# A change to a kernel

A Trainium2 kernel in Tile for eight cores. Each change is traced through the code before it is run; then its result is given, and at the end why.

## The inputs

From the reference program:

~~~python
kernel_name = 'mk_xattn_ffn_d1_seqx_r8_694b48'
~~~

The reference program's inputs, by name, type and shape, before any split over the cores:

~~~text
x: bfloat16 [8, 256, 128]
ctx_2048: bfloat16 [8, 512, 256]
L0_xattn_w_qkv: bfloat16 [384, 128]
L0_xattn_w_proj: bfloat16 [128, 128]
L0_xattn_b_proj: bfloat16 [128]
L0_ffn_conf_w: bfloat16 [8, 128]
L0_ffn_conf_b: bfloat16 [8]
L0_ffn_gate_w: bfloat16 [8, 512, 128]
L0_ffn_up_w: bfloat16 [8, 512, 128]
L0_ffn_down_w: bfloat16 [8, 128, 512]
L0_ffn_wealth: bfloat16 [8]
~~~

## The kernel

This version passes the check below.

~~~python
from concourse import mybir
from concourse.masks import make_identity
F32 = mybir.dt.float32
BF = mybir.dt.bfloat16
ACT = mybir.ActivationFunctionType
ALU = mybir.AluOpType
AX = mybir.AxisListType
GROUPS = [list(range(8))]
def input_shard_spec():
    d = ("core_a", "core_b", "hbm")
    return {
        "x": (d, None, None),
        "ctx_2048": (d, None, None),
        "L0_ffn_gate_w": (d, None, None),
        "L0_ffn_up_w": (d, None, None),
        "L0_ffn_down_w": (d, None, None),
    }
def kernel(tc, ins, outs):
    nc = tc.nc
    out = outs[0]
    x, ctx = ins["x"], ins["ctx_2048"]
    with (
        tc.sbuf_pool(name="const", bufs=1) as cp,
        tc.sbuf_pool(name="work", bufs=3) as wp,
        tc.sbuf_pool(name="pexp", bufs=4) as pp,
        tc.psum_pool(name="psS", bufs=2) as psS,
        tc.psum_pool(name="psA", bufs=2) as psA,
    ):
        x_sb = cp.tile([128, 2, 128], BF, name="x_sb")
        nc.sync.dma_start(out=x_sb[:], in_=x[0].rearrange("(t p) c -> p t c", p=128))
        wq_sb = cp.tile([128, 3, 128], BF, name="wq_sb")
        nc.scalar.dma_start(out=wq_sb[:], in_=ins["L0_xattn_w_qkv"][:, :].rearrange("(t p) c -> p t c", p=128))
        ctx_sb = cp.tile([128, 4, 256], BF, name="ctx_sb")
        nc.sync.dma_start(out=ctx_sb[:], in_=ctx[0].rearrange("(t p) c -> p t c", p=128))
        gw_sb = cp.tile([128, 4, 128], BF, name="gw_sb")
        uw_sb = cp.tile([128, 4, 128], BF, name="uw_sb")
        dw_sb = cp.tile([128, 512], BF, name="dw_sb")
        nc.sync.dma_start(out=gw_sb[:], in_=ins["L0_ffn_gate_w"][0].rearrange("(t p) c -> p t c", p=128))
        nc.scalar.dma_start(out=uw_sb[:], in_=ins["L0_ffn_up_w"][0].rearrange("(t p) c -> p t c", p=128))
        nc.sync.dma_start(out=dw_sb[:], in_=ins["L0_ffn_down_w"][0])
        wp_sb = cp.tile([128, 128], BF, name="wp_sb")
        nc.scalar.dma_start(out=wp_sb[:], in_=ins["L0_xattn_w_proj"][:, :])
        cw_sb = cp.tile([8, 128], BF, name="cw_sb")
        nc.sync.dma_start(out=cw_sb[:], in_=ins["L0_ffn_conf_w"][:, :])
        bp_sb = cp.tile([128, 128], BF, name="bp_sb")
        nc.sync.dma_start(out=bp_sb[:], in_=ins["L0_xattn_b_proj"][:].partition_broadcast(128))
        cb_sb = cp.tile([128, 8], BF, name="cb_sb")
        nc.sync.dma_start(out=cb_sb[:], in_=ins["L0_ffn_conf_b"][:].partition_broadcast(128))
        we_sb = cp.tile([128, 8], BF, name="we_sb")
        nc.sync.dma_start(out=we_sb[:], in_=ins["L0_ffn_wealth"][:].partition_broadcast(128))
        ident = cp.tile([128, 128], BF, name="ident")
        make_identity(nc, ident[:])
        neghalf = cp.tile([128, 2], F32, name="neghalf")
        nc.gpsimd.memset(neghalf[:], -0.5)
        maskf = cp.tile([128, 16, 128], BF, name="maskf")
        msk = cp.tile([128, 16], F32, name="msk")
        nc.vector.tensor_reduce(out=msk[:], in_=ident[:].rearrange("p (h d) -> p h d", d=8), axis=AX.X, op=ALU.add)
        nc.vector.tensor_copy(out=maskf[:], in_=msk[:].unsqueeze(2).to_broadcast([128, 16, 128]))
        vx = cp.tile([128, 6, 16, 9], BF, name="vx")
        nc.gpsimd.memset(vx[:], 1.0)
        iota8 = cp.tile([128, 8], F32, name="iota8")
        nc.gpsimd.iota(iota8[:], pattern=[[1, 8]], base=0, channel_multiplier=0, allow_small_or_imprecise_dtypes=True)
        nc.gpsimd.tensor_copy(out=vx[:, 0:4, :, 0:8], in_=ctx_sb[:, :, 128:256].rearrange("p t (h d) -> p t h d", d=8))
        def layernorm(src, dst, ntile, tag):
            st = wp.tile([128, ntile, 6], F32, name="st", tag="st" + tag)
            mv = wp.tile([128, ntile, 2], F32, name="mv", tag="mv" + tag)
            for t in range(ntile):
                nc.vector.bn_stats(out=st[:, t, :], in_=src[:, t, :])
            for t in range(ntile):
                nc.vector.bn_aggr(out=mv[:, t, :], in_=st[:, t, :])
            ve = wp.tile([128, ntile], F32, name="ve", tag="ve" + tag)
            nc.gpsimd.tensor_scalar(out=ve[:], in0=mv[:, :, 1], scalar1=1e-5, scalar2=None, op0=ALU.add)
            rs = wp.tile([128, ntile], F32, name="rs", tag="rs" + tag)
            nc.gpsimd.tensor_tensor(out=rs[:], in0=ve[:], in1=neghalf[:, 0:ntile], op=ALU.pow)
            for t in range(ntile):
                nc.vector.tensor_scalar(out=dst[:, t, :], in0=src[:, t, :], scalar1=mv[:, t, 0:1], scalar2=rs[:, t:t + 1], op0=ALU.subtract, op1=ALU.mult)
        xn = cp.tile([128, 2, 128], BF, name="xn")
        layernorm(x_sb, xn, 2, "a")
        wqT = cp.tile([128, 3, 128], BF, name="wqT")
        ps = psA.tile([128, 3, 128], BF, name="pst", tag="a")
        for t in range(3):
            nc.tensor.transpose(ps[:, t, :], wq_sb[:, t, :], ident[:])
        nc.scalar.copy(out=wqT[:], in_=ps[:])
        kT = cp.tile([128, 768], BF, name="kT")
        ps = psA.tile([128, 4, 128], BF, name="pst", tag="a")
        for t in range(4):
            nc.tensor.transpose(ps[:, t, :], ctx_sb[:, t, 0:128], ident[:])
        nc.scalar.copy(out=kT[:, 0:512], in_=ps[:].rearrange("p a b -> p (a b)"))
        xnT = cp.tile([128, 256], BF, name="xnT")
        ps = psA.tile([128, 2, 128], BF, name="pst", tag="a")
        for t in range(2):
            nc.tensor.transpose(ps[:, t, :], xn[:, t, :], ident[:])
        nc.vector.tensor_copy(out=xnT[:], in_=ps[:].rearrange("p a b -> p (a b)"))
        qk = psA.tile([128, 2, 256], F32, name="qk", tag="a")
        nc.tensor.matmul(qk[:, 0, :], wqT[:, 0, :], xnT[:], start=True, stop=True)
        nc.tensor.matmul(qk[:, 1, :], wqT[:, 1, :], xnT[:], start=True, stop=True)
        qT = cp.tile([128, 256], BF, name="qT")
        nc.vector.tensor_copy(out=qT[:], in_=qk[:, 0, :])
        nc.vector.tensor_copy(out=kT[:, 512:768], in_=qk[:, 1, :])
        vs = psA.tile([128, 2, 128], F32, name="vs", tag="a")
        for t in range(2):
            nc.tensor.matmul(vs[:, t, :], xnT[:, t * 128:(t + 1) * 128], wqT[:, 2, :], start=True, stop=True)
        nc.vector.tensor_copy(out=vx[:, 4:6, :, 0:8], in_=vs[:].rearrange("p t (h d) -> p t h d", d=8))
        qblk = cp.tile([128, 2, 16, 128], BF, name="qblk")
        for t in range(2):
            for hq in range(4):
                nc.vector.tensor_tensor(
                    out=qblk[:, t, hq * 4:hq * 4 + 4, :],
                    in0=qT[:, t * 128:(t + 1) * 128].unsqueeze(1).to_broadcast([128, 4, 128]),
                    in1=maskf[:, hq * 4:hq * 4 + 4, :], op=ALU.mult)
        wT = cp.tile([128, 12, 128], BF, name="wT")
        wall = cp.tile([128, 8, 12, 128], BF, name="wall")
        for j, srcw in enumerate((gw_sb, uw_sb, dw_sb)):
            ps = psA.tile([128, 4, 128], BF, name="pst", tag="a")
            for t in range(4):
                s = srcw[:, t, :] if j < 2 else srcw[:, t * 128:(t + 1) * 128]
                nc.tensor.transpose(ps[:, t, :], s, ident[:])
            nc.vector.tensor_copy(out=wT[:, j * 4:j * 4 + 4, :], in_=ps[:])
        with tc.collective(replica_groups=GROUPS, shared_outs=[wall[:]], sems=1) as cc:
            cc.remote_dma_broadcast_einops(
                wall[:].rearrange("p r a b -> p r (a b)"), wT[:].rearrange("p a b -> p (a b)"), remote_sem=cc.sems[0], repeat="R p f -> S p R f")
            cc.wait_inc(cc.sems[0], 16, acquire=[wall[:]])
        wpT = cp.tile([128, 128], BF, name="wpT")
        cwT = cp.tile([128, 8], BF, name="cwT")
        ps = psA.tile([128, 2, 128], BF, name="pst", tag="a")
        nc.tensor.transpose(ps[:, 0, :], wp_sb[:], ident[:])
        nc.tensor.transpose(ps[:, 1, 0:8], cw_sb[:], ident[0:8, 0:8])
        nc.vector.tensor_copy(out=wpT[:], in_=ps[:, 0, :])
        nc.vector.tensor_copy(out=cwT[:], in_=ps[:, 1, 0:8])
        xb = cp.tile([128, 2, 128], F32, name="xb")
        for t in range(2):
            nc.gpsimd.tensor_tensor(out=xb[:, t, :], in0=x_sb[:, t, :], in1=bp_sb[:], op=ALU.add)
        SC = 8 ** -0.5
        x1 = cp.tile([128, 2, 128], F32, name="x1")
        x2 = cp.tile([128, 2, 128], BF, name="x2")
        x2T = cp.tile([128, 256], BF, name="x2T")
        comb = cp.tile([128, 2, 8], F32, name="comb")
        def s_unit(t, j):
            sp = psS.tile([128, 3, 512], F32, name="sp", tag="s")
            for b in range(3):
                u = 3 * j + b
                kt, hq = u // 4, u % 4
                nc.tensor.matmul(sp[:, b, :], kT[:, kt * 128:(kt + 1) * 128],
                                 qblk[:, t, hq * 4:hq * 4 + 4, :].rearrange("p a b -> p (a b)"), start=True, stop=True)
            pe = pp.tile([128, 3, 4, 128], BF, name="pe", tag="pe")
            nc.scalar.activation(out=pe[:].rearrange("p a b c -> p a (b c)"), in_=sp[:], func=ACT.Exp, scale=SC)
            return pe
        def pv_unit(o, pe, j):
            for b in range(3):
                u = 3 * j + b
                kt, hq = u // 4, u % 4
                for hh in range(4):
                    h = hq * 4 + hh
                    nc.tensor.matmul(o[:, h, :], pe[:, b, hh, :], vx[:, kt, h, :],
                                     start=(u == 0 and hh == 0), stop=(kt == 5), skip_group_check=True)
        for t in range(2):
            o = psA.tile([128, 16, 9], F32, name="o", tag="a")
            prev = None
            for j in range(8):
                pe = s_unit(t, j)
                if prev is not None:
                    pv_unit(o, prev, j - 1)
                prev = pe
            pv_unit(o, prev, 7)
            rd = wp.tile([128, 16], F32, name="rd")
            nc.vector.reciprocal(out=rd[:], in_=o[:, :, 8])
            a = wp.tile([128, 16, 8], BF, name="a")
            nc.vector.tensor_tensor(out=a[:], in0=o[:, :, 0:8], in1=rd[:].unsqueeze(2).to_broadcast([128, 16, 8]), op=ALU.mult)
            ps = psA.tile([128, 128], BF, name="pst", tag="a")
            nc.tensor.transpose(ps[:], a[:].rearrange("p h d -> p (h d)"), ident[:])
            aT = wp.tile([128, 128], BF, name="aT")
            nc.vector.tensor_copy(out=aT[:], in_=ps[:])
            pj = psA.tile([128, 128], F32, name="pj", tag="a")
            nc.tensor.matmul(pj[:], aT[:], wpT[:], start=True, stop=True)
            nc.vector.tensor_tensor(out=x1[:, t, :], in0=pj[:], in1=xb[:, t, :], op=ALU.add)
            layernorm(x1[:, t:t + 1, :], x2[:, t:t + 1, :], 1, "b")
            ps = psA.tile([128, 128], BF, name="pst", tag="a")
            nc.tensor.transpose(ps[:], x2[:, t, :], ident[:])
            nc.vector.tensor_copy(out=x2T[:, t * 128:(t + 1) * 128], in_=ps[:])
            lg = psA.tile([128, 8], F32, name="lg", tag="a")
            nc.tensor.matmul(lg[:], x2T[:, t * 128:(t + 1) * 128], cwT[:], start=True, stop=True)
            z = wp.tile([128, 8], F32, name="z")
            nc.vector.tensor_tensor(out=z[:], in0=lg[:], in1=cb_sb[:], op=ALU.add)
            nc.scalar.activation(out=z[:], in_=z[:], func=ACT.Exp, scale=-1.0)
            nc.vector.tensor_scalar(out=z[:], in0=z[:], scalar1=1.0, scalar2=None, op0=ALU.add)
            nc.vector.reciprocal(out=z[:], in_=z[:])
            nc.vector.tensor_tensor(out=z[:], in0=z[:], in1=we_sb[:], op=ALU.mult)
            m8 = wp.tile([128, 8], F32, name="m8")
            i8 = wp.tile([128, 8], mybir.dt.uint32, name="i8")
            nc.vector.max_with_indices(m8[:], i8[:], z[:])
            idf = wp.tile([128, 2], F32, name="idf")
            nc.vector.tensor_copy(out=idf[:], in_=i8[:, 0:2])
            e2 = wp.tile([128, 1], F32, name="e2")
            nc.vector.tensor_tensor(out=e2[:], in0=m8[:, 1:2], in1=m8[:, 0:1], op=ALU.subtract)
            nc.scalar.activation(out=e2[:], in_=e2[:], func=ACT.Exp)
            w12 = wp.tile([128, 2], F32, name="w12")
            nc.vector.tensor_scalar(out=w12[:, 0:1], in0=e2[:], scalar1=1.0, scalar2=None, op0=ALU.add)
            nc.vector.reciprocal(out=w12[:, 0:1], in_=w12[:, 0:1])
            nc.vector.tensor_tensor(out=w12[:, 1:2], in0=e2[:], in1=w12[:, 0:1], op=ALU.mult)
            c0 = wp.tile([128, 8], F32, name="c0")
            nc.vector.tensor_scalar(out=c0[:], in0=iota8[:], scalar1=idf[:, 0:1], scalar2=w12[:, 0:1], op0=ALU.is_equal, op1=ALU.mult)
            c1 = wp.tile([128, 8], F32, name="c1")
            nc.vector.tensor_scalar(out=c1[:], in0=iota8[:], scalar1=idf[:, 1:2], scalar2=w12[:, 1:2], op0=ALU.is_equal, op1=ALU.mult)
            nc.vector.tensor_tensor(out=comb[:, t, :], in0=c0[:], in1=c1[:], op=ALU.add)
        ob = cp.tile([128, 2, 128], BF, name="ob")
        for t in range(2):
            for e in range(8):
                gu = psS.tile([128, 3, 4, 128], F32, name="gu", tag="s")
                for half in range(2):
                    for c in range(4):
                        nc.tensor.matmul(gu[:, half, c, :], wall[:, e, half * 4 + c, :], x2T[:, t * 128:(t + 1) * 128], start=True, stop=True)
                sil = wp.tile([128, 4, 128], BF, name="sil")
                nc.scalar.activation(out=sil[:], in_=gu[:, 0], func=ACT.Silu)
                hh = wp.tile([128, 4, 128], BF, name="hh")
                nc.vector.tensor_tensor(out=hh[:], in0=gu[:, 1], in1=sil[:], op=ALU.mult)
                dn = psA.tile([128, 128], F32, name="dn", tag="a")
                for c in range(4):
                    nc.tensor.matmul(dn[:], hh[:, c, :], wall[:, e, 8 + c, :], start=(c == 0), stop=(c == 3))
                nc.vector.scalar_tensor_tensor(
                    out=(x1 if e < 7 else ob)[:, t, :], in0=dn[:], scalar=comb[:, t, e:e + 1], in1=x1[:, t, :], op0=ALU.mult, op1=ALU.add)
        every = cp.tile([128, 8, 256], BF, name="every")
        with tc.collective(replica_groups=GROUPS, shared_outs=[every[:]], sems=1) as cc:
            cc.remote_dma_broadcast_einops(every[:], ob[:].rearrange("p a b -> p (a b)"), remote_sem=cc.sems[0], repeat="R p f -> S p R f")
            cc.wait_inc(cc.sems[0], 16, acquire=[every[:]])
        nc.sync.dma_start(out=out[:, :, :].rearrange("b (t p) c -> p b t c", p=128), in_=every[:].rearrange("p b (t c) -> p b t c", t=2))
~~~

## The check

Each version is built for the chip and then run in the instruction-level simulator with its race detector on. The run must end, and the outputs must be finite and agree with the reference within bounds. A version can fail by a data race, a semaphore race, a deadlock, NaN or inf, wrong values, a read of memory that it has not written, or a refusal by the build. The simulator fills memory that was never written with NaN and refuses most reads of bytes that still belong to an earlier tile. Tile gives a tile its slot at its first write; tiles of one tag take their slots in the order in which the code first writes them, while other ready work may be reordered; a deadlock over slots is found when the kernel is built.

## Change 1, to the kernel above

~~~diff
--- before.py
+++ after.py
@@ -19,27 +19,29 @@
     nc = tc.nc
     out = outs[0]
     x, ctx = ins["x"], ins["ctx_2048"]
+    NI = 2
     with (
         tc.sbuf_pool(name="const", bufs=1) as cp,
         tc.sbuf_pool(name="work", bufs=3) as wp,
-        tc.sbuf_pool(name="pexp", bufs=4) as pp,
-        tc.psum_pool(name="psS", bufs=2) as psS,
+        tc.sbuf_pool(name="pexp", bufs=5) as pp,
+        tc.psum_pool(name="psS", bufs=3) as psS,
         tc.psum_pool(name="psA", bufs=2) as psA,
     ):
         x_sb = cp.tile([128, 2, 128], BF, name="x_sb")
-        nc.sync.dma_start(out=x_sb[:], in_=x[0].rearrange("(t p) c -> p t c", p=128))
+        for t in range(2):
+            nc.sync.dma_start(out=x_sb[:, t, :], in_=x[0, t * 128:(t + 1) * 128, :])
         wq_sb = cp.tile([128, 3, 128], BF, name="wq_sb")
         nc.scalar.dma_start(out=wq_sb[:], in_=ins["L0_xattn_w_qkv"][:, :].rearrange("(t p) c -> p t c", p=128))
         ctx_sb = cp.tile([128, 4, 256], BF, name="ctx_sb")
-        nc.sync.dma_start(out=ctx_sb[:], in_=ctx[0].rearrange("(t p) c -> p t c", p=128))
+        nc.scalar.dma_start(out=ctx_sb[:], in_=ctx[0].rearrange("(t p) c -> p t c", p=128))
         gw_sb = cp.tile([128, 4, 128], BF, name="gw_sb")
         uw_sb = cp.tile([128, 4, 128], BF, name="uw_sb")
         dw_sb = cp.tile([128, 512], BF, name="dw_sb")
         nc.sync.dma_start(out=gw_sb[:], in_=ins["L0_ffn_gate_w"][0].rearrange("(t p) c -> p t c", p=128))
-        nc.scalar.dma_start(out=uw_sb[:], in_=ins["L0_ffn_up_w"][0].rearrange("(t p) c -> p t c", p=128))
+        nc.sync.dma_start(out=uw_sb[:], in_=ins["L0_ffn_up_w"][0].rearrange("(t p) c -> p t c", p=128))
         nc.sync.dma_start(out=dw_sb[:], in_=ins["L0_ffn_down_w"][0])
         wp_sb = cp.tile([128, 128], BF, name="wp_sb")
-        nc.scalar.dma_start(out=wp_sb[:], in_=ins["L0_xattn_w_proj"][:, :])
+        nc.sync.dma_start(out=wp_sb[:], in_=ins["L0_xattn_w_proj"][:, :])
         cw_sb = cp.tile([8, 128], BF, name="cw_sb")
         nc.sync.dma_start(out=cw_sb[:], in_=ins["L0_ffn_conf_w"][:, :])
         bp_sb = cp.tile([128, 128], BF, name="bp_sb")
@@ -50,174 +52,258 @@
         nc.sync.dma_start(out=we_sb[:], in_=ins["L0_ffn_wealth"][:].partition_broadcast(128))
         ident = cp.tile([128, 128], BF, name="ident")
         make_identity(nc, ident[:])
-        neghalf = cp.tile([128, 2], F32, name="neghalf")
+        neghalf = cp.tile([128, 1], F32, name="neghalf")
         nc.gpsimd.memset(neghalf[:], -0.5)
         maskf = cp.tile([128, 16, 128], BF, name="maskf")
         msk = cp.tile([128, 16], F32, name="msk")
         nc.vector.tensor_reduce(out=msk[:], in_=ident[:].rearrange("p (h d) -> p h d", d=8), axis=AX.X, op=ALU.add)
         nc.vector.tensor_copy(out=maskf[:], in_=msk[:].unsqueeze(2).to_broadcast([128, 16, 128]))
         vx = cp.tile([128, 6, 16, 9], BF, name="vx")
-        nc.gpsimd.memset(vx[:], 1.0)
+        nc.gpsimd.memset(vx[:, :, :, 8:9], 1.0)
         iota8 = cp.tile([128, 8], F32, name="iota8")
         nc.gpsimd.iota(iota8[:], pattern=[[1, 8]], base=0, channel_multiplier=0, allow_small_or_imprecise_dtypes=True)
-        nc.gpsimd.tensor_copy(out=vx[:, 0:4, :, 0:8], in_=ctx_sb[:, :, 128:256].rearrange("p t (h d) -> p t h d", d=8))
-        def layernorm(src, dst, ntile, tag):
-            st = wp.tile([128, ntile, 6], F32, name="st", tag="st" + tag)
-            mv = wp.tile([128, ntile, 2], F32, name="mv", tag="mv" + tag)
-            for t in range(ntile):
-                nc.vector.bn_stats(out=st[:, t, :], in_=src[:, t, :])
-            for t in range(ntile):
-                nc.vector.bn_aggr(out=mv[:, t, :], in_=st[:, t, :])
-            ve = wp.tile([128, ntile], F32, name="ve", tag="ve" + tag)
-            nc.gpsimd.tensor_scalar(out=ve[:], in0=mv[:, :, 1], scalar1=1e-5, scalar2=None, op0=ALU.add)
-            rs = wp.tile([128, ntile], F32, name="rs", tag="rs" + tag)
-            nc.gpsimd.tensor_tensor(out=rs[:], in0=ve[:], in1=neghalf[:, 0:ntile], op=ALU.pow)
-            for t in range(ntile):
-                nc.vector.tensor_scalar(out=dst[:, t, :], in0=src[:, t, :], scalar1=mv[:, t, 0:1], scalar2=rs[:, t:t + 1], op0=ALU.subtract, op1=ALU.mult)
+        def ln_stats(src, tag):
+            st = wp.tile([128, 6], F32, name="st", tag="st" + tag)
+            mv = wp.tile([128, 2], F32, name="mv", tag="mv" + tag)
+            rs = wp.tile([128, 1], F32, name="rs", tag="rs" + tag)
+            nc.vector.bn_stats(out=st[:], in_=src)
+            nc.vector.bn_aggr(out=mv[:], in_=st[:])
+            nc.vector.tensor_scalar(out=mv[:, 1:2], in0=mv[:, 1:2], scalar1=1e-5, scalar2=None, op0=ALU.add)
+            nc.gpsimd.tensor_tensor(out=rs[:], in0=mv[:, 1:2], in1=neghalf[:], op=ALU.pow)
+            return mv, rs
+        def ln_apply(src, dst, mv, rs):
+            nc.vector.tensor_scalar(out=dst, in0=src, scalar1=mv[:, 0:1], scalar2=rs[:], op0=ALU.subtract, op1=ALU.mult)
         xn = cp.tile([128, 2, 128], BF, name="xn")
-        layernorm(x_sb, xn, 2, "a")
         wqT = cp.tile([128, 3, 128], BF, name="wqT")
-        ps = psA.tile([128, 3, 128], BF, name="pst", tag="a")
+        kT = cp.tile([128, 768], BF, name="kT")
+        xnT = cp.tile([128, 256], BF, name="xnT")
+        qT = cp.tile([128, 256], BF, name="qT")
+        qblk = cp.tile([128, 2, 16, 128], BF, name="qblk")
+        def xn_transpose(t):
+            ps = psA.tile([128, 128], BF, name="pst", tag="a")
+            nc.tensor.transpose(ps[:], xn[:, t, :], ident[:])
+            nc.vector.tensor_copy(out=xnT[:, t * 128:(t + 1) * 128], in_=ps[:])
+        def q_proj(t):
+            qk = psA.tile([128, 128], F32, name="qk", tag="a")
+            nc.tensor.matmul(qk[:], wqT[:, 0, :], xnT[:, t * 128:(t + 1) * 128], start=True, stop=True)
+            nc.vector.tensor_copy(out=qT[:, t * 128:(t + 1) * 128], in_=qk[:])
+        def q_block(t, hq, eng):
+            eng.tensor_tensor(
+                out=qblk[:, t, hq * 4:hq * 4 + 4, :],
+                in0=qT[:, t * 128:(t + 1) * 128].unsqueeze(1).to_broadcast([128, 4, 128]),
+                in1=maskf[:, hq * 4:hq * 4 + 4, :], op=ALU.mult)
+        mv0, rs0 = ln_stats(x_sb[:, 0, :], "a")
+        mv1, rs1 = ln_stats(x_sb[:, 1, :], "a")
+        ln_apply(x_sb[:, 0, :], xn[:, 0, :], mv0, rs0)
+        ps = psS.tile([128, 3, 128], BF, name="pst", tag="s")
         for t in range(3):
             nc.tensor.transpose(ps[:, t, :], wq_sb[:, t, :], ident[:])
         nc.scalar.copy(out=wqT[:], in_=ps[:])
-        kT = cp.tile([128, 768], BF, name="kT")
-        ps = psA.tile([128, 4, 128], BF, name="pst", tag="a")
+        xn_transpose(0)
+        ln_apply(x_sb[:, 1, :], xn[:, 1, :], mv1, rs1)
+        q_proj(0)
+        ps = psS.tile([128, 4, 128], BF, name="pst", tag="s")
         for t in range(4):
             nc.tensor.transpose(ps[:, t, :], ctx_sb[:, t, 0:128], ident[:])
         nc.scalar.copy(out=kT[:, 0:512], in_=ps[:].rearrange("p a b -> p (a b)"))
-        xnT = cp.tile([128, 256], BF, name="xnT")
-        ps = psA.tile([128, 2, 128], BF, name="pst", tag="a")
-        for t in range(2):
-            nc.tensor.transpose(ps[:, t, :], xn[:, t, :], ident[:])
-        nc.vector.tensor_copy(out=xnT[:], in_=ps[:].rearrange("p a b -> p (a b)"))
-        qk = psA.tile([128, 2, 256], F32, name="qk", tag="a")
-        nc.tensor.matmul(qk[:, 0, :], wqT[:, 0, :], xnT[:], start=True, stop=True)
-        nc.tensor.matmul(qk[:, 1, :], wqT[:, 1, :], xnT[:], start=True, stop=True)
-        qT = cp.tile([128, 256], BF, name="qT")
-        nc.vector.tensor_copy(out=qT[:], in_=qk[:, 0, :])
-        nc.vector.tensor_copy(out=kT[:, 512:768], in_=qk[:, 1, :])
-        vs = psA.tile([128, 2, 128], F32, name="vs", tag="a")
-        for t in range(2):
-            nc.tensor.matmul(vs[:, t, :], xnT[:, t * 128:(t + 1) * 128], wqT[:, 2, :], start=True, stop=True)
-        nc.vector.tensor_copy(out=vx[:, 4:6, :, 0:8], in_=vs[:].rearrange("p t (h d) -> p t h d", d=8))
-        qblk = cp.tile([128, 2, 16, 128], BF, name="qblk")
-        for t in range(2):
-            for hq in range(4):
-                nc.vector.tensor_tensor(
-                    out=qblk[:, t, hq * 4:hq * 4 + 4, :],
-                    in0=qT[:, t * 128:(t + 1) * 128].unsqueeze(1).to_broadcast([128, 4, 128]),
-                    in1=maskf[:, hq * 4:hq * 4 + 4, :], op=ALU.mult)
+        for hq in range(4):
+            q_block(0, hq, nc.vector)
+        nc.gpsimd.tensor_copy(out=vx[:, 0:4, :, 0:8], in_=ctx_sb[:, :, 128:256].rearrange("p t (h d) -> p t h d", d=8))
+        SC = 8 ** -0.5
+        x1 = cp.tile([128, 2, 128], F32, name="x1")
+        x2 = cp.tile([128, 2, 128], BF, name="x2")
+        x2T = cp.tile([128, 256], BF, name="x2T")
+        comb = cp.tile([128, 2, 8], F32, name="comb")
+        xb = cp.tile([128, 2, 128], F32, name="xb")
+        ob = cp.tile([128, 2, 128], BF, name="ob")
         wT = cp.tile([128, 12, 128], BF, name="wT")
         wall = cp.tile([128, 8, 12, 128], BF, name="wall")
-        for j, srcw in enumerate((gw_sb, uw_sb, dw_sb)):
+        wpT = cp.tile([128, 128], BF, name="wpT")
+        cwT = cp.tile([128, 8], BF, name="cwT")
+        def s_unit(t, j):
+            sp = psS.tile([128, 2, 512], F32, name="sp", tag="s")
+            for b in range(2):
+                u = 2 * j + b
+                kt, hq = u // 4, u % 4
+                nc.tensor.matmul(sp[:, b, :], kT[:, kt * 128:(kt + 1) * 128],
+                                 qblk[:, t, hq * 4:hq * 4 + 4, :].rearrange("p a b -> p (a b)"), start=True, stop=True)
+            pe = pp.tile([128, 2, 4, 128], BF, name="pe", tag="pe")
+            nc.scalar.activation(out=pe[:].rearrange("p a b c -> p a (b c)"), in_=sp[:], func=ACT.Exp, scale=SC)
+            return pe
+        def pv_unit(o, pe, j):
+            for b in range(2):
+                u = 2 * j + b
+                kt, hq = u // 4, u % 4
+                for hh in range(4):
+                    h = hq * 4 + hh
+                    nc.tensor.matmul(o[:, h, :], pe[:, b, hh, :], vx[:, kt, h, :],
+                                     start=(u == 0 and hh == 0), stop=(kt == 5), skip_group_check=True)
+        def self_kv():
+            xn_transpose(1)
+            qk = psA.tile([128, 256], F32, name="qk", tag="a")
+            nc.tensor.matmul(qk[:], wqT[:, 1, :], xnT[:], start=True, stop=True)
+            nc.vector.tensor_copy(out=kT[:, 512:768], in_=qk[:])
+            vs = psA.tile([128, 2, 128], F32, name="vs", tag="a")
+            for t in range(2):
+                nc.tensor.matmul(vs[:, t, :], xnT[:, t * 128:(t + 1) * 128], wqT[:, 2, :], start=True, stop=True)
+            nc.vector.tensor_copy(out=vx[:, 4:6, :, 0:8], in_=vs[:].rearrange("p t (h d) -> p t h d", d=8))
+        def q_second():
+            q_proj(1)
+            for hq in range(4):
+                q_block(1, hq, nc.vector)
+        def wtrans(j):
+            srcw = (gw_sb, uw_sb, dw_sb)[j]
             ps = psA.tile([128, 4, 128], BF, name="pst", tag="a")
             for t in range(4):
                 s = srcw[:, t, :] if j < 2 else srcw[:, t * 128:(t + 1) * 128]
                 nc.tensor.transpose(ps[:, t, :], s, ident[:])
             nc.vector.tensor_copy(out=wT[:, j * 4:j * 4 + 4, :], in_=ps[:])
-        with tc.collective(replica_groups=GROUPS, shared_outs=[wall[:]], sems=1) as cc:
-            cc.remote_dma_broadcast_einops(
-                wall[:].rearrange("p r a b -> p r (a b)"), wT[:].rearrange("p a b -> p (a b)"), remote_sem=cc.sems[0], repeat="R p f -> S p R f")
-            cc.wait_inc(cc.sems[0], 16, acquire=[wall[:]])
-        wpT = cp.tile([128, 128], BF, name="wpT")
-        cwT = cp.tile([128, 8], BF, name="cwT")
-        ps = psA.tile([128, 2, 128], BF, name="pst", tag="a")
-        nc.tensor.transpose(ps[:, 0, :], wp_sb[:], ident[:])
-        nc.tensor.transpose(ps[:, 1, 0:8], cw_sb[:], ident[0:8, 0:8])
-        nc.vector.tensor_copy(out=wpT[:], in_=ps[:, 0, :])
-        nc.vector.tensor_copy(out=cwT[:], in_=ps[:, 1, 0:8])
-        xb = cp.tile([128, 2, 128], F32, name="xb")
-        for t in range(2):
-            nc.gpsimd.tensor_tensor(out=xb[:, t, :], in0=x_sb[:, t, :], in1=bp_sb[:], op=ALU.add)
-        SC = 8 ** -0.5
-        x1 = cp.tile([128, 2, 128], F32, name="x1")
-        x2 = cp.tile([128, 2, 128], BF, name="x2")
-        x2T = cp.tile([128, 256], BF, name="x2T")
-        comb = cp.tile([128, 2, 8], F32, name="comb")
-        def s_unit(t, j):
-            sp = psS.tile([128, 3, 512], F32, name="sp", tag="s")
-            for b in range(3):
-                u = 3 * j + b
-                kt, hq = u // 4, u % 4
-                nc.tensor.matmul(sp[:, b, :], kT[:, kt * 128:(kt + 1) * 128],
-                                 qblk[:, t, hq * 4:hq * 4 + 4, :].rearrange("p a b -> p (a b)"), start=True, stop=True)
-            pe = pp.tile([128, 3, 4, 128], BF, name="pe", tag="pe")
-            nc.scalar.activation(out=pe[:].rearrange("p a b c -> p a (b c)"), in_=sp[:], func=ACT.Exp, scale=SC)
-            return pe
-        def pv_unit(o, pe, j):
-            for b in range(3):
-                u = 3 * j + b
-                kt, hq = u // 4, u % 4
-                for hh in range(4):
-                    h = hq * 4 + hh
-                    nc.tensor.matmul(o[:, h, :], pe[:, b, hh, :], vx[:, kt, h, :],
-                                     start=(u == 0 and hh == 0), stop=(kt == 5), skip_group_check=True)
-        for t in range(2):
-            o = psA.tile([128, 16, 9], F32, name="o", tag="a")
-            prev = None
-            for j in range(8):
-                pe = s_unit(t, j)
-                if prev is not None:
-                    pv_unit(o, prev, j - 1)
-                prev = pe
-            pv_unit(o, prev, 7)
-            rd = wp.tile([128, 16], F32, name="rd")
-            nc.vector.reciprocal(out=rd[:], in_=o[:, :, 8])
-            a = wp.tile([128, 16, 8], BF, name="a")
-            nc.vector.tensor_tensor(out=a[:], in0=o[:, :, 0:8], in1=rd[:].unsqueeze(2).to_broadcast([128, 16, 8]), op=ALU.mult)
-            ps = psA.tile([128, 128], BF, name="pst", tag="a")
-            nc.tensor.transpose(ps[:], a[:].rearrange("p h d -> p (h d)"), ident[:])
-            aT = wp.tile([128, 128], BF, name="aT")
-            nc.vector.tensor_copy(out=aT[:], in_=ps[:])
-            pj = psA.tile([128, 128], F32, name="pj", tag="a")
-            nc.tensor.matmul(pj[:], aT[:], wpT[:], start=True, stop=True)
-            nc.vector.tensor_tensor(out=x1[:, t, :], in0=pj[:], in1=xb[:, t, :], op=ALU.add)
-            layernorm(x1[:, t:t + 1, :], x2[:, t:t + 1, :], 1, "b")
-            ps = psA.tile([128, 128], BF, name="pst", tag="a")
-            nc.tensor.transpose(ps[:], x2[:, t, :], ident[:])
-            nc.vector.tensor_copy(out=x2T[:, t * 128:(t + 1) * 128], in_=ps[:])
-            lg = psA.tile([128, 8], F32, name="lg", tag="a")
-            nc.tensor.matmul(lg[:], x2T[:, t * 128:(t + 1) * 128], cwT[:], start=True, stop=True)
-            z = wp.tile([128, 8], F32, name="z")
-            nc.vector.tensor_tensor(out=z[:], in0=lg[:], in1=cb_sb[:], op=ALU.add)
-            nc.scalar.activation(out=z[:], in_=z[:], func=ACT.Exp, scale=-1.0)
-            nc.vector.tensor_scalar(out=z[:], in0=z[:], scalar1=1.0, scalar2=None, op0=ALU.add)
-            nc.vector.reciprocal(out=z[:], in_=z[:])
-            nc.vector.tensor_tensor(out=z[:], in0=z[:], in1=we_sb[:], op=ALU.mult)
-            m8 = wp.tile([128, 8], F32, name="m8")
-            i8 = wp.tile([128, 8], mybir.dt.uint32, name="i8")
-            nc.vector.max_with_indices(m8[:], i8[:], z[:])
-            idf = wp.tile([128, 2], F32, name="idf")
-            nc.vector.tensor_copy(out=idf[:], in_=i8[:, 0:2])
-            e2 = wp.tile([128, 1], F32, name="e2")
-            nc.vector.tensor_tensor(out=e2[:], in0=m8[:, 1:2], in1=m8[:, 0:1], op=ALU.subtract)
-            nc.scalar.activation(out=e2[:], in_=e2[:], func=ACT.Exp)
-            w12 = wp.tile([128, 2], F32, name="w12")
-            nc.vector.tensor_scalar(out=w12[:, 0:1], in0=e2[:], scalar1=1.0, scalar2=None, op0=ALU.add)
-            nc.vector.reciprocal(out=w12[:, 0:1], in_=w12[:, 0:1])
-            nc.vector.tensor_tensor(out=w12[:, 1:2], in0=e2[:], in1=w12[:, 0:1], op=ALU.mult)
-            c0 = wp.tile([128, 8], F32, name="c0")
-            nc.vector.tensor_scalar(out=c0[:], in0=iota8[:], scalar1=idf[:, 0:1], scalar2=w12[:, 0:1], op0=ALU.is_equal, op1=ALU.mult)
-            c1 = wp.tile([128, 8], F32, name="c1")
-            nc.vector.tensor_scalar(out=c1[:], in0=iota8[:], scalar1=idf[:, 1:2], scalar2=w12[:, 1:2], op0=ALU.is_equal, op1=ALU.mult)
-            nc.vector.tensor_tensor(out=comb[:, t, :], in0=c0[:], in1=c1[:], op=ALU.add)
-        ob = cp.tile([128, 2, 128], BF, name="ob")
-        for t in range(2):
-            for e in range(8):
-                gu = psS.tile([128, 3, 4, 128], F32, name="gu", tag="s")
-                for half in range(2):
-                    for c in range(4):
-                        nc.tensor.matmul(gu[:, half, c, :], wall[:, e, half * 4 + c, :], x2T[:, t * 128:(t + 1) * 128], start=True, stop=True)
-                sil = wp.tile([128, 4, 128], BF, name="sil")
+        def wgather():
+            with tc.collective(replica_groups=GROUPS, shared_outs=[wall[:]], sems=1) as cc:
+                cc.remote_dma_broadcast_einops(
+                    wall[:].rearrange("p r a b -> p r (a b)"), wT[:].rearrange("p a b -> p (a b)"), remote_sem=cc.sems[0], repeat="R p f -> S p R f")
+                cc.wait_inc(cc.sems[0], 16, acquire=[wall[:]])
+        def small_trans():
+            ps = psA.tile([128, 2, 128], BF, name="pst", tag="a")
+            nc.tensor.transpose(ps[:, 0, :], wp_sb[:], ident[:])
+            nc.tensor.transpose(ps[:, 1, 0:8], cw_sb[:], ident[0:8, 0:8])
+            nc.vector.tensor_copy(out=wpT[:], in_=ps[:, 0, :])
+            nc.vector.tensor_copy(out=cwT[:], in_=ps[:, 1, 0:8])
+            for t in range(2):
+                nc.gpsimd.tensor_tensor(out=xb[:, t, :], in0=x_sb[:, t, :], in1=bp_sb[:], op=ALU.add)
+        def chain(t, o):
+            S = {}
+            def c0():
+                rd = wp.tile([128, 16], F32, name="rd")
+                nc.vector.reciprocal(out=rd[:], in_=o[:, :, 8])
+                a = wp.tile([128, 16, 8], BF, name="a")
+                nc.vector.tensor_tensor(out=a[:], in0=o[:, :, 0:8], in1=rd[:].unsqueeze(2).to_broadcast([128, 16, 8]), op=ALU.mult)
+                ps = psA.tile([128, 128], BF, name="pst", tag="a")
+                nc.tensor.transpose(ps[:], a[:].rearrange("p h d -> p (h d)"), ident[:])
+                S["aT"] = aT = wp.tile([128, 128], BF, name="aT")
+                nc.vector.tensor_copy(out=aT[:], in_=ps[:])
+            def c1():
+                pj = psA.tile([128, 128], F32, name="pj", tag="a")
+                nc.tensor.matmul(pj[:], S["aT"][:], wpT[:], start=True, stop=True)
+                nc.vector.tensor_tensor(out=x1[:, t, :], in0=pj[:], in1=xb[:, t, :], op=ALU.add)
+                mv, rs = ln_stats(x1[:, t, :], "b")
+                ln_apply(x1[:, t, :], x2[:, t, :], mv, rs)
+            def c2():
+                ps = psA.tile([128, 128], BF, name="pst", tag="a")
+                nc.tensor.transpose(ps[:], x2[:, t, :], ident[:])
+                nc.vector.tensor_copy(out=x2T[:, t * 128:(t + 1) * 128], in_=ps[:])
+            def c3():
+                lg = psA.tile([128, 8], F32, name="lg", tag="a")
+                nc.tensor.matmul(lg[:], x2T[:, t * 128:(t + 1) * 128], cwT[:], start=True, stop=True)
+                S["z"] = z = wp.tile([128, 8], F32, name="z")
+                nc.vector.tensor_tensor(out=z[:], in0=lg[:], in1=cb_sb[:], op=ALU.add)
+                nc.scalar.activation(out=z[:], in_=z[:], func=ACT.Tanh, scale=0.5)
+            def c4():
+                z = S["z"]
+                nc.vector.tensor_scalar(out=z[:], in0=z[:], scalar1=0.5, scalar2=0.5, op0=ALU.mult, op1=ALU.add)
+                nc.vector.tensor_tensor(out=z[:], in0=z[:], in1=we_sb[:], op=ALU.mult)
+                m8 = wp.tile([128, 8], F32, name="m8")
+                i8 = wp.tile([128, 8], mybir.dt.uint32, name="i8")
+                nc.vector.max_with_indices(m8[:], i8[:], z[:])
+                S["idf"] = idf = wp.tile([128, 2], F32, name="idf")
+                nc.vector.tensor_copy(out=idf[:], in_=i8[:, 0:2])
+                S["dl"] = dl = wp.tile([128, 2], F32, name="dl")
+                nc.vector.tensor_tensor(out=dl[:, 0:1], in0=m8[:, 0:1], in1=m8[:, 1:2], op=ALU.subtract)
+                nc.vector.tensor_tensor(out=dl[:, 1:2], in0=m8[:, 1:2], in1=m8[:, 0:1], op=ALU.subtract)
+                nc.scalar.activation(out=dl[:], in_=dl[:], func=ACT.Tanh, scale=0.5)
+            def c5():
+                dl, idf = S["dl"], S["idf"]
+                w12 = wp.tile([128, 2], F32, name="w12")
+                nc.vector.tensor_scalar(out=w12[:], in0=dl[:], scalar1=0.5, scalar2=0.5, op0=ALU.mult, op1=ALU.add)
+                c0_ = wp.tile([128, 8], F32, name="c0")
+                nc.vector.tensor_scalar(out=c0_[:], in0=iota8[:], scalar1=idf[:, 0:1], scalar2=w12[:, 0:1], op0=ALU.is_equal, op1=ALU.mult)
+                c1_ = wp.tile([128, 8], F32, name="c1")
+                nc.vector.tensor_scalar(out=c1_[:], in0=iota8[:], scalar1=idf[:, 1:2], scalar2=w12[:, 1:2], op0=ALU.is_equal, op1=ALU.mult)
+                nc.vector.tensor_tensor(out=comb[:, t, :], in0=c0_[:], in1=c1_[:], op=ALU.add)
+            return [c0, c1, c2, c3, c4, c5]
+        def f_gu(t, e):
+            gu = psS.tile([128, 2, 4, 128], F32, name="gu", tag="s")
+            for half in range(2):
+                for c in range(4):
+                    nc.tensor.matmul(gu[:, half, c, :], wall[:, e, half * 4 + c, :], x2T[:, t * 128:(t + 1) * 128], start=True, stop=True)
+            return gu
+        def f_act(gu, tanh):
+            sil = wp.tile([128, 4, 128], BF, name="sil")
+            hh = wp.tile([128, 4, 128], BF, name="hh")
+            if tanh:
+                nc.scalar.activation(out=sil[:], in_=gu[:, 0], func=ACT.Tanh, scale=0.5)
+                th = wp.tile([128, 4, 128], BF, name="th")
+                nc.vector.scalar_tensor_tensor(out=th[:], in0=sil[:], scalar=1.0, in1=gu[:, 0], op0=ALU.add, op1=ALU.mult)
+                nc.vector.scalar_tensor_tensor(out=hh[:], in0=gu[:, 1], scalar=0.5, in1=th[:], op0=ALU.mult, op1=ALU.mult)
+            else:
                 nc.scalar.activation(out=sil[:], in_=gu[:, 0], func=ACT.Silu)
-                hh = wp.tile([128, 4, 128], BF, name="hh")
                 nc.vector.tensor_tensor(out=hh[:], in0=gu[:, 1], in1=sil[:], op=ALU.mult)
-                dn = psA.tile([128, 128], F32, name="dn", tag="a")
-                for c in range(4):
-                    nc.tensor.matmul(dn[:], hh[:, c, :], wall[:, e, 8 + c, :], start=(c == 0), stop=(c == 3))
-                nc.vector.scalar_tensor_tensor(
-                    out=(x1 if e < 7 else ob)[:, t, :], in0=dn[:], scalar=comb[:, t, e:e + 1], in1=x1[:, t, :], op0=ALU.mult, op1=ALU.add)
+            return hh
+        def f_down(t, e, hh):
+            dn = psA.tile([128, 128], F32, name="dn", tag="a")
+            for c in range(4):
+                nc.tensor.matmul(dn[:], hh[:, c, :], wall[:, e, 8 + c, :], start=(c == 0), stop=(c == 3))
+            nc.vector.scalar_tensor_tensor(
+                out=(x1 if e < 7 else ob)[:, t, :], in0=dn[:], scalar=comb[:, t, e:e + 1], in1=x1[:, t, :], op0=ALU.mult, op1=ALU.add)
+        pre = {3: [lambda: wtrans(0)], 4: [lambda: wtrans(1)], 5: [lambda: wtrans(2), wgather], 7: [small_trans]}
+        pes = {0: s_unit(0, 0), 1: s_unit(0, 1)}
+        self_kv()
+        o0 = None
+        for j in range(2, 12):
+            pes[j] = s_unit(0, j)
+            if j == 2:
+                q_second()
+                o0 = psA.tile([128, 16, 9], F32, name="o", tag="a")
+            elif j in pre:
+                for f in pre[j]:
+                    f()
+            pv_unit(o0, pes.pop(j - 2), j - 2)
+        pend = [(10, pes.pop(10)), (11, pes.pop(11))]
+        ch = chain(0, o0)
+        o1 = None
+        gq = {}
+        for j in range(12):
+            pes[j] = s_unit(1, j)
+            if pend:
+                jj, pe = pend.pop(0)
+                pv_unit(o0, pe, jj)
+            if j == 2:
+                ch[0]()
+                o1 = psA.tile([128, 16, 9], F32, name="o", tag="a")
+            if j >= 2:
+                pv_unit(o1, pes.pop(j - 2), j - 2)
+            if 3 <= j < 8:
+                ch[j - 2]()
+            if j in (6, 8) and NI:
+                e = (j - 6) // 2
+                gq[e] = f_act(f_gu(0, e), True)
+            if j in (8, 10) and NI:
+                e = (j - 8) // 2
+                f_down(0, e, gq[e])
+        ch1 = chain(1, o1)
+        units = [(0, e) for e in range(NI, 8)] + [(1, e) for e in range(8)]
+        n = len(units)
+        pv_unit(o1, pes.pop(10), 10)
+        gus, hhs = {}, {}
+        nxt_ch = 0
+        for k in range(n + 2):
+            if k < n:
+                t, e = units[k]
+                if t == 1:
+                    while nxt_ch < 6:
+                        ch1[nxt_ch]()
+                        nxt_ch += 1
+                gus[k] = f_gu(t, e)
+            if k == 0:
+                pv_unit(o1, pes.pop(11), 11)
+            if 1 <= k <= n:
+                hhs[k - 1] = f_act(gus.pop(k - 1), False)
+            if k >= 2:
+                t, e = units[k - 2]
+                f_down(t, e, hhs.pop(k - 2))
+            if nxt_ch < 6 and k >= 0:
+                ch1[nxt_ch]()
+                nxt_ch += 1
         every = cp.tile([128, 8, 256], BF, name="every")
         with tc.collective(replica_groups=GROUPS, shared_outs=[every[:]], sems=1) as cc:
             cc.remote_dma_broadcast_einops(every[:], ob[:].rearrange("p a b -> p (a b)"), remote_sem=cc.sems[0], repeat="R p f -> S p R f")
~~~

### Trace

1. The hunks in order.
 - Pools: `pexp` goes from 4 to 5 slots, and `psS` from 2 to 3 slots. `NI = 2` is new.
 - Loads: `x_sb` comes in two DMAs. `ctx_sb` moves to the scalar queue; `uw_sb` and `wp_sb` move to sync.
 - `neghalf` becomes [128, 1]. The `vx` memset covers column 8 only.
 - Layernorm splits into `ln_stats` and `ln_apply`, one row tile at a time.
 - The `wq` and `ctx` transposes use psS tag "s". q, k and v are made in pieces on psA tag "a".
 - Score units go from 3 to 2 banks, so 8 units become 12, with PV two units behind.
 - Weight transposes, the gather and the small transposes move inside the first attention loop.
 - The post-attention block becomes closures `c0`..`c5`. Sigmoid and softmax go through Tanh.
 - FFN becomes `f_gu`, `f_act`, `f_down`. Experts 0 and 1 of row tile 0 run early, with Tanh for Silu.

2. PSUM space. `sp` [128, 2, 512] F32 is 4096 bytes, two banks. `gu` [128, 2, 4, 128] F32 is also 4096. `pst` under "s" is 768 or 1024 bytes and takes a max-size slot. 3 × 2 banks plus psA 2 × 1 gives 8 banks, the number the Trainium skill's PSUM page gives. Each `sp[:, b, :]` and each `gu[:, half]` is exactly one 2 KiB bank, so no matmul crosses a bank. SBUF growth is one 2 KiB `pe` slot, smaller `pe` tiles and a small `th`.

3. Is `vx` fully written without the full memset? Column 8 is set for all 6 × 16 entries. Columns 0:8 of kt 0..3 come from `ctx_sb[:, :, 128:256]`, and those of kt 4..5 from `vs` in `self_kv()`. All precede the first `pv_unit`, at j = 2. Every byte has a writer.

4. `ln_stats`: `bn_aggr` writes mv [128, 2], the variance column gets 1e-5 in place on Vector, and GpSimd raises it to `neghalf[:]`, shapes [128, 1] on both sides and SBUF only. Two "a" stat sets are live before the first apply; three slots exist per tag. `xn[:, 1, :]` is written before `self_kv()` calls `xn_transpose(1)`.

5. Order of q, k, v. `q_proj(0)` needs `wqT` and `xnT[:, 0:128]`; both have earlier writers. `s_unit(0, 0)` and `(0, 1)` use u = 0..3, hence kt = 0, `kT[:, 0:128]` and `qblk[:, 0]`, all written. kt = 4 begins at u = 16, j = 8, after `self_kv()`. `qblk[:, 1]` is filled by `q_second()` at j = 2 of the first loop; its first reader is `s_unit(1, 0)`.

6. Unit arithmetic. `u = 2 * j + b` with j = 0..11 gives 0..23, kt 0..5 and hq 0..3, each pair once. For `o`, only u = 0, hh = 0 has start. By the skill's PSUM page this clears bits over the whole bank and its quadrants; the other heads find clear bits and overwrite in u = 0..3, then accumulate. No other group sits in that bank while `o` lives, because live tiles have separate slots.

7. `pes` bookkeeping. First loop: at j = 2 unit 0 is consumed, at j = 11 unit 9; 10 and 11 go to `pend`. Second loop: j = 0 makes unit 0 and consumes old 10; j = 1 consumes old 11; j = 2 starts `o1` with unit 0; j = 11 consumes 9. Unit 10 follows the loop and unit 11 comes at k = 0. At most three `pe` tiles are unconsumed against five slots.

8. Does psA deadlock with two slots while `o0` is held? `o0` is first written at j = 2, after the q tile. Then `wtrans(0)`, `wtrans(1)`, `wtrans(2)` and `small_trans` take a tile each. Strict rotation would hand the second of them `o0`'s slot, and in code order `o0` finishes only behind it. Slots however come from a free pool, so the free slot is reused each time the Vector copy releases it. None of these four tiles depends on `o0`. In the second loop at j = 2, `ch[0]` takes the other slot for `ps`, after `a` has read `o0`; `o1` then has `o0`'s slot. With `o1` held, `pj`, `ps`, `lg` and `dn` go through one slot singly, each drained by a Vector op that needs no later psA tile. At k = 0 `pv_unit(o1, ..., 11)` precedes `ch1[0]()`. No cycle.

9. Could psS jam? The two `pst` tiles drain through ACT copies, and each `sp` through its own Exp. `f_gu(0, 0)` at j = 6 is followed at once by `f_act`. In the last loop `gus[k]` is written before `f_act(gus.pop(k - 1))`: two live, three slots.

10. The gather. `wtrans(0..2)` at j = 3, 4, 5 fill `wT[:, 0:12]`, then `wgather` broadcasts it and waits for 16 with `acquire=[wall[:]]`. The first `wall` read is at j = 6 of the second loop. The `wall` bytes have no earlier user, so an early arrival from a peer destroys nothing. Each core reaches the gather without needing a later result of another. The body and its semaphore count are unaltered.

11. Chain timing, row tile 0. `ch[1]`..`ch[5]` run at j = 3..7, so `x2T[:, 0:128]` exists at j = 4, before `f_gu(0, 0)` at j = 6; `comb[:, 0]` at j = 7, before `f_down(0, 0)` at j = 8. `xb`, `wpT` and `cwT` were written at j = 7 of the first loop. `chain(1, o1)` is made after `o1` exists; `t` and `o` are parameters, so the closures bind correctly. `ch1` advances at k = 0..5, and `units[6]` is (1, 0), so `x2T[:, 128:256]` and `comb[:, 1]` are ready.

12. Expert coverage. Early e = 0, 1 for t = 0, then 2..7 and 0..7: 16 in all. `hh` at j = 6 and j = 8 coexist until `f_down` at j = 8: two of three slots. Last trip: n = 14, k = 14 does `f_act` of 13 and `f_down` of 12; k = 15 does 13, which is (1, 7) into `ob`.

13. Algebra. tanh(x/2)·0.5 + 0.5 is sigmoid(x), so `z` and both `w12` columns agree with the old formulas. `th` = (tanh(g/2) + 1)·g and `hh` = 0.5·up·th, which is up·silu(g). The extra bf16 rounding of `th` is small.

14. Operand legality and banks. `th` and `hh` each take one PSUM input, within the PSUM page's limit of one for Vector. GpSimd touches `ctx_sb`, `xb`, `mv`, `rs` only, never PSUM. Vector reads `gu[:, 0]` only after ACT wrote `sil`, a true dependency, so ACT and Vector do not meet on that bank; `gu[:, 1]` has only Vector as reader.

15. No fault found. The riskiest new access is the psA tile at `wtrans(1)` while `o0` stays open, closed by free-pool allocation and the copy `nc.vector.tensor_copy(out=wT[:, j * 4:j * 4 + 4, :], in_=ps[:])`. Left over are small risks: scheduling around slots and a numerical difference near a routing tie. The forecast is a pass.

Verdict before the run: it passes the check (chance of passing: 86 in 100).

### Result

The version passed the check.

## Why change 1 passed

A near version read memory that it had not written, or went out of bounds:

~~~text
concourse.bass_interp.WorkerFailure: Worker process crashed during simulation: 4 (exit code 1)
Worker 4 raised RuntimeError: Attempt to read data for sbuf tensor wT_197 (id: 41) accessed memory that's partially uninitialized
~~~

From that version to this one:

~~~diff
--- before.py
+++ after.py
@@ -246,5 +246,5 @@
             nc.vector.scalar_tensor_tensor(
                 out=(x1 if e < 7 else ob)[:, t, :], in0=dn[:], scalar=comb[:, t, e:e + 1], in1=x1[:, t, :], op0=ALU.mult, op1=ALU.add)
-        pre = {0: [self_kv], 1: [q_second], 2: [lambda: wtrans(0)], 3: [lambda: wtrans(1)], 4: [lambda: wtrans(2), wgather], 6: [small_trans]}
+        pre = {3: [lambda: wtrans(0)], 4: [lambda: wtrans(1)], 5: [lambda: wtrans(2), wgather], 7: [small_trans]}
         pes = {0: s_unit(0, 0), 1: s_unit(0, 1)}
         self_kv()
~~~

The weight gather reads all of `wT` ([128, 12, 128]), and three `wtrans` calls fill it four blocks at a time. Those calls are entries in `pre`, and the loop `for j in range(2, 12)` reaches `pre` only through `elif j in pre`, behind `if j == 2`. An entry therefore runs only under keys 3 to 11. Here the keys are 3, 4, 5 and 7, so `wtrans(0)`, `wtrans(1)` and `wtrans(2)` run in that order, and `wgather` follows the last inside key 5. All twelve blocks have a writer before the broadcast.

The near version kept `lambda: wtrans(0)` under key 2. There `if j == 2` takes `q_second()` and skips the entry, so `wT[:, 0:4, :]` is never written while `wtrans(1)`, `wtrans(2)` and `wgather` still run. The message names `wT_197` as "partially uninitialized". The reader is not named; the only printed read of `wT` is the broadcast, so that is the likely one. Its keys 0 and 1 were dead too, but harmlessly: `self_kv()` and `q_second()` are called elsewhere.

The deciding rule, that most reads of never-written bytes, this one among them, are refused, comes from the check and the message; the skipped entry comes from the code. In the earlier kernel the plain loop over `(gw_sb, uw_sb, dw_sb)` ran unconditionally. The pass settles nothing about a chip.

The trace in hindsight. The forecast was right. Step 10 decided it: it placed `wtrans(0..2)` at j = 3, 4, 5 ahead of `wgather`, which is the true order. It did not quote `elif j in pre` or note that a key of 2 would be skipped, and step 15 named a psA slot as the riskiest place instead.

Step 14 is false in "GpSimd touches `ctx_sb`, `xb`, `mv`, `rs` only": among others, it also writes `neghalf`, `vx` and `iota8`, and reads `x_sb`, `bp_sb` and `neghalf`. All are SBUF tiles, so "never PSUM" still holds.

The result settles the doubt in step 15 about slots at build time and about values near a routing tie for the inputs used.

To carry over. When straight-line work is moved into a table keyed by loop index, check each key against the loop's range and against any earlier branch that takes the same index, then confirm every block of the later reader's tile still has a writer.
